# A change to a kernel

A Trainium2 kernel in raw Bass. Each change is traced through the code before it is run; then its result is given, and at the end why.

## The inputs

The reference program's inputs, by name, type and shape:

~~~text
L0_attn_x: float32 [16, 256, 128]
L0_attn_Wq: float32 [128, 128]
L0_attn_Wk: float32 [128, 128]
L0_attn_Wv: float32 [128, 128]
L0_ffn_ln1_w: float32 [128]
L0_ffn_ln1_b: float32 [128]
L0_ffn_ln2_w: float32 [128]
L0_ffn_ln2_b: float32 [128]
L0_ffn_w_qkv: float32 [128, 384]
L0_ffn_b_qkv: float32 [384]
L0_ffn_w_o: float32 [128, 128]
L0_ffn_b_o: float32 [128]
L0_ffn_w_gate: float32 [128, 8]
L0_ffn_w1: float32 [8, 128, 512]
L0_ffn_b1: float32 [8, 512]
L0_ffn_w2: float32 [8, 512, 128]
L0_ffn_b2: float32 [8, 128]
L1_attn_P_q: float32 [16, 128, 64]
L1_attn_P_k: float32 [16, 128, 64]
L1_attn_P_v: float32 [16, 128, 64]
L1_attn_P_o: float32 [16, 128, 64]
L1_ffn_gate_w: float32 [16, 128]
L1_ffn_w1: float32 [16, 128, 256]
L1_ffn_w2: float32 [16, 256, 128]
~~~

## The kernel

This version passes the check below. Parts that the changes do not touch are left out, as marked.

~~~python
from contextlib import ExitStack
import concourse.bass as bass
from concourse import mybir
F32 = mybir.dt.float32
F32R = mybir.dt.float32r
BF16 = mybir.dt.bfloat16
I32 = mybir.dt.int32
U32 = mybir.dt.uint32
ALU = mybir.AluOpType
ACT = mybir.ActivationFunctionType
AX = mybir.AxisListType
ds = bass.ds
P = 128
EPS = 1e-5
NEVER = -1e38
W_LOADS = 17
SEMAPHORES = """
x_loaded w_loaded p_loaded moe_w_loaded ident_zero ident_ready consts_made zero_ready tables_zeroed dve_step
stats_taken spread_ready root_ready xn_ready yn_ready hb_ready
w_turned w_turned_copied pq_turned pq_copied pk_turned pk_copied a_made a_copied po_turned po_copied b1_turned b1_copied
# ... lines 21 to 29 stand in the diff
def build(nc, A, out):
    B, S, D = A["L0_attn_x"].shape
    NT = B * S // P
# ... lines 33 to 38 left out
    JOBS = 2 * B
    DK = A["L1_attn_P_q"].shape[2]
    DV = A["L1_attn_P_v"].shape[2]
    E0, _, F0 = A["L0_ffn_w1"].shape
    E1, _, F1 = A["L1_ffn_w1"].shape
    TOP = 2
    SLOTS = 256
    STEPS0 = NT * P * TOP // SLOTS + E0
    CAP = int(1.25 * NT * P * TOP / E1)
    CT = CAP // P
# ... lines 49 to 54 stand in the diff
        def sb(name, shape, dt=F32, into=ctx):
            return into.enter_context(nc.sbuf_tensor(name, shape, dt))
        s = {n: ctx.enter_context(nc.semaphore(n)) for n in SEMAPHORES}
        rows_sent = [ctx.enter_context(nc.semaphore(f"rows_sent{j}")) for j in range(4)]
        m_sent = [ctx.enter_context(nc.semaphore(f"m_sent{j}")) for j in range(4)]
# ... lines 60 to 66 stand in the diff
        XN = sb("XN", [P, NT, D])
        YN = sb("YN", [P, NT, D])
        HB = sb("HB", [P, NT, D])
# ... lines 70 to 73 left out
        ones = sb("ones", [P, P])
        before = sb("before", [P, P])
# ... lines 76 to 81 left out
        bo = sb("bo", [P, D])
# ... lines 83 to 101 left out
        tw = sb("tw", [P, TOP, NT])
        tmp = sb("tmp", [P, 4, NT])
        slot = sb("slot", [P, TOP, NT])
        slot_to = sb("slot_to", [P, TOP, NT], I32)
        slot_from = sb("slot_from", [P, TOP, NT], I32)
# ... lines 107 to 114 left out
        with ExitStack() as early:
# ... lines 116 to 118 left out
            wg1raw = sb("wg1raw", [E1, D], F32, early)
# ... lines 120 to 124 left out
        with ExitStack() as routing:
            LG = sb("LG", [P, NT, E1], F32, routing)
            OH = sb("OH", [P, TOP, NT, E1], F32, routing)
# ... lines 128 to 136 stand in the diff
            va = [sb(f"va{j}", [P, QT, HEADS, 32], F32, first) for j in range(4)]
            negm = [sb(f"negm{a}", [P, QT, HEADS], F32, first) for a in range(2)]
            mT = [sb(f"mT{a}", [HEADS, S], F32R, first) for a in range(2)]
            probs = sb("probs", [P, 2, 4, S], F32, first)
            ctxT = sb("ctxT", [P, 4, S], F32, first)
            rec = sb("rec", [P, 2 * HEADS], F32, first)
            o = sb("o", [P, QT, D], F32, first)
            oT = sb("oT", [P, S], F32, first)
# ... lines 145 to 156 left out
        ps = ctx.enter_context(nc.psum_tensor("ps", [P, 8, 512], F32))
        ps_s, ps_t, ps_pv, ps_m = ps[:, 0:2, :], ps[:, 2:4, :], ps[:, 4:6, :], ps[:, 6:8, :]
# ... lines 159 to 162 left out
        def _(sp):
# ... lines 164 to 207 left out
            def job(pas, q, j, more=4):
                send_m(q, j + 1)
                if more >= 4:
                    stage(pas, q, j + 4)
                if more >= 3:
                    send_rows(q, j + 3)
# ... lines 214 to 224 left out
            for pas in range(2):
                q0 = half_q * pas
# ... lines 227 to 277 left out
            for j, more in ((5, 2), (6, 1)):
                job(1, JOBS // 4 - 2, j, more)
            sp.wait_ge(s["xn_ready"], 2 * NT)
            def stage1(b, p):
                if not isinstance(b, int):
                    sp.wait_ge(s["u_ready"], 5 * b - 9)
                sp.dma_start(xs[p][:, :, :], XN[:, ds(2 * b, 2), :]).then_inc(xs_staged[p], 16)
            stage1(0, 0)
            stage1(1, 1)
            with sp.Fori(0, BEFORE // 2) as h:
# ... lines 288 to 293 stand in the diff
                sp.dma_start(ex[p]["w1"][:, 0:F1], A["L1_ffn_w1"][ds(e, 1), :, :].rearrange("a d f -> d (a f)")).then_inc(up_in[p], 16)
            def load_w2(e, p):
                sp.dma_start(ex[p]["w2"][:, 0:F1 // P, :], A["L1_ffn_w2"][ds(e, 1), :, :].rearrange("a (f p) d -> p (a f) d", p=P)).then_inc(down_in[p], 16)
            def store_expert(e, p):
                sp.wait_ge(s["e_added"], STEPS0 + e + 1)
                sp.dma_start(yg[1][ds(e * CAP, CAP), :].rearrange("(k p) d -> p k d", p=P), ex[p]["y"][:, :, :]).then_inc(e_stored[p], 16)
# ... lines 300 to 323 left out
        def _(pool):
# ... lines 325 to 338 left out
            pool.memset(ones[:, :], 1.0).then_inc(s["consts_made"], 1)
            pool.iota(revi[:, :], pattern=[[-1, E1]], base=E1, channel_multiplier=0).then_inc(s["consts_made"], 1)
            pool.iota(stepi[:, :], pattern=[[1, STEPS0]], base=0, channel_multiplier=0).then_inc(s["consts_made"], 1)
            pool.iota(dumpi[:, :, :], pattern=[[P * TOP, NT], [1, TOP]], base=ROWS1, channel_multiplier=TOP).then_inc(s["consts_made"], 1)
            pool.iota(capi[:, :], pattern=[[CAP, E1]], base=0, channel_multiplier=0).then_inc(s["consts_made"], 1)
# ... lines 344 to 349 left out
            def scatter(l, rows_of, n):
                t, k = n // TOP, n % TOP
                pool.indirect_dma_start(
                    out=xg[l], out_offset=bass.IndirectOffsetOnAxis(ap=slot_to[:, k, t:t + 1].bitcast(U32), axis=0),
# ... lines 354 to 364 stand in the diff
                scatter(0, YN, n)
            for p in range(2):
# ... lines 367 to 373 stand in the diff
                    pool.wait_ge(s["diag_summed"], n - 1)
                eye = ident[:, :].unsqueeze(1).broadcast_to([P, 4, P])
                pool.tensor_tensor(DG[p][:, 0], EX0[p][:, :, :], eye, ALU.mult).then_inc(s["diag_masked"], 1)
# ... lines 377 to 384 stand in the diff
            m = 0
            for n in range(4 * BEFORE, 4 * B):
                diagonal(n, n % 2)
                if n % 4:
                    for m in range(m, min(m + 4, TOP * NT)):
                        gather(1, m)
                    m += 1
            for m in range(m, TOP * NT):
                gather(1, m)
        @block.scalar
        def _(act):
# ... lines 396 to 416 left out
            def experts():
# ... lines 418 to 426 left out
                act.wait_ge(s["weights_ready"], 1)
# ... lines 428 to 432 left out
            def attention(pas):
                q0 = JOBS // 8 * pas
                def copy_o(n):
                    act.wait_ge(s["ot_turned"], n + 1)
                    act.activation(oT[:, :], ps_m[:, 0, 0:S], ACT.Copy).then_inc(s["ot_copied"], 1)
                def job(n, first=False, new=False):
                    for u in range(UNITS):
                        exps(n, u, new and u < 2)
                        if pas == 0 and not first and u == UNITS - 2:
                            copy_o(n - 1)
                    act.wait_ge(s["pv_done"], 8 * n + 8)
                    if not new:
                        act.wait_ge(s["ct_turned"], n)
                    act.activation(ctxT[:, :, :], ps_pv.rearrange("p b (c q) -> p (b c) q", c=2), ACT.Copy).then_inc(s["ct_copied"], 1)
# ... lines 447 to 452 stand in the diff
                if pas:
                    experts()
                for n in last3:
                    job(n)
                if pas == 0:
                    copy_o(last3[-1])
            def route(l):
                for n in range(NT // 4):
                    act.wait_ge(s["rt_turned"], NT // 4 * l + n + 1)
                    if n >= 2:
                        act.wait_ge(s["rt_logits"], NT // 4 * l + n - 1)
                    if l == 0:
                        act.activation(rT[n % 2][:, :], ps[:, n % 2, :], ACT.Identity, scale=lnw[:, 2:3], bias=lnw[:, 3:4]).then_inc(s["rt_copied"], 1)
                    else:
                        act.activation(rT[n % 2][:, :], ps[:, n % 2, :], ACT.Copy).then_inc(s["rt_copied"], 1)
# ... lines 468 to 475 stand in the diff
            act.wait_ge(s["odds_ready"], 3)
            act.activation(TA[:, :, :], LG[:, :, :], ACT.Exp, scale=-1.0).then_inc(s["odds_ready"], 1)
            def copy_u(b, g):
                if not (isinstance(b, int) and b == 0 and g < 2):
# ... lines 480 to 498 left out
            def sequence(b, p, last=False):
                if not (isinstance(b, int) and b < 2):
                    act.wait_ge(s["share_ready"], b - 1)
                for g in range(4):
                    exps1(b, g, p)
                    if not (last and g >= 2):
                        ahead(b, g)
# ... lines 506 to 525 left out
        def _(dve):
            steps = [0]
            def then(ins):
                steps[0] += 1
                ins.then_inc(s["dve_step"], 1)
                dve.wait_ge(s["dve_step"], steps[0])
            def take_stats(src, t):
                dve.bn_stats(flat(stats[:, ds(t, 1), :]), flat(src[:, ds(t, 1), :])).then_inc(s["stats_taken"], 1)
            def layer_norm(r, src, dst, ready, done, taken=False):
                if not taken:
                    with dve.Fori(0, NT // 8) as h:
                        for k in range(8):
                            take_stats(src, 8 * h + k)
                dve.wait_ge(s["stats_taken"], NT * (r + 1))
                me, mo, ve, vo = (stats[:, :, k] for k in (1, 4, 2, 5))
                dve.tensor_tensor(st[:, 0, :], me, mo, ALU.add).then_inc(s["dve_step"], 1)
                dve.tensor_tensor(st[:, 1, :], me, mo, ALU.subtract).then_inc(s["dve_step"], 1)
                steps[0] += 2
                then(dve.tensor_tensor(st[:, 2, :], ve, vo, ALU.add))
                then(dve.tensor_scalar(st[:, 0, :], st[:, 0, :], 0.5, None, ALU.mult))
                then(dve.scalar_tensor_tensor(out=st[:, 1, :], in0=st[:, 1, :], scalar=0.25, in1=st[:, 1, :], op0=ALU.mult, op1=ALU.mult))
                then(dve.scalar_tensor_tensor(out=st[:, 2, :], in0=st[:, 2, :], scalar=1.0 / D, in1=st[:, 1, :], op0=ALU.mult, op1=ALU.add))
                dve.tensor_scalar(st[:, 3, :], st[:, 2, :], EPS, None, ALU.add).then_inc(s["spread_ready"], 1)
                dve.wait_ge(s["root_ready"], r + 1)
                then(dve.reciprocal(st[:, 5, :], st[:, 4, :]))
                with dve.Fori(0, NT // 8) as h:
                    for k in range(8):
                        t = 8 * h + k
                        dve.tensor_scalar(flat(dst[:, ds(t, 1), :]), flat(src[:, ds(t, 1), :]), st[:, 0, ds(t, 1)], st[:, 5, ds(t, 1)],
                                          ALU.subtract, ALU.mult).then_inc(s[ready], 1)
                dve.wait_ge(s[ready], done)
            dve.wait_ge(s["x_loaded"], 64)
# ... lines 558 to 564 stand in the diff
            dve.tensor_copy(b1T[:, :], ps_pv[:, 1, E1:E1 + E0 * F0 // P]).then_inc(s["w_turned_copied"], 1)
            dve.wait_ge(s["consts_made"], 9)
# ... lines 567 to 569 left out
            def attention(pas):
                q0 = JOBS // 8 * pas
                n0 = 4 * q0
                def turn(n, p, pas=pas):
                    dve.wait_ge(s["xt_turned"], n + 1)
                    if pas == 1:
                        dve.tensor_copy(xT[p][:, :], ps_m[:, 1, 0:S]).then_inc(s["xt_copied"], 1)
                    else:
                        dve.tensor_scalar(xT[p][:, :], ps_m[:, 1, 0:S], lnw[:, 0:1], lnw[:, 1:2], ALU.mult, ALU.add).then_inc(s["xt_copied"], 1)
                def split(n, j, t, pas=pas):
# ... lines 580 to 583 left out
                    if pas == 1:
                        dve.tensor_copy(nat[p][:, hi, :], src).then_inc(s["qk_split"], 1)
                        dve.wait_ge(s["qk_split"], 4 * n + 2 * t + 1)
                        dve.tensor_tensor(nat[p][:, lo, :], src, nat[p][:, hi, :].bitcast(F32), ALU.subtract).then_inc(s["qk_split"], 1)
# ... lines 588 to 607 left out
                def normalise(n):
# ... lines 609 to 611 left out
                    for k in range(QT):
                        wk = ps_m[:, k, :].rearrange("p (c i dg r) -> p c i dg r", c=2, i=4, dg=2)
                        rk = rec[:, 16 * k:16 * k + 16].rearrange("p (c i dg) -> p c i dg", c=2, i=4)
# ... lines 615 to 618 left out
                def add(n):
                    if pas == 0:
                        dve.wait_ge(s["wo_done"], n + 1)
                        h = HB[:, ds(2 * n, 2), :]
                        dve.tensor_tensor(h, ps_m[:, 0, S:2 * S].rearrange("p (k d) -> p k d", k=QT), h, ALU.add).then_inc(s["h_added"], 1)
                        dve.wait_ge(s["h_added"], n + 1)
                        for k in range(QT):
                            take_stats(HB, 2 * n + k)
                    else:
                        dve.wait_ge(s["o_ready"], 4 * n + 4)
                        x = X[:, ds(2 * n - 2 * B, 2), :]
                        dve.tensor_tensor(x, x, o[:, :, :], ALU.add).then_inc(s["x_added"], 1)
                        dve.wait_ge(s["x_added"], n - B + 1)
                if pas == 0:
# ... lines 633 to 637 left out
                    for j in range(2):
                        for u in range(UNITS):
# ... lines 640 to 646 stand in the diff
                        if more >= 2:
# ... lines 648 to 653 stand in the diff
                            if u in (1, 2):
                                split(n + 3, j + 3, u - 1, of)
                            if u == 3:
                                keep_v(n + 3, j + 3, of)
                        if u == 4 and not first:
                            normalise(n - 1)
# ... lines 660 to 671 stand in the diff
                    experts()
                for j in range(1, 4):
                    job(last, j, 3 if pas == 0 else 3 - j)
                normalise(4 * last + 3)
                add(4 * last + 3)
            def experts():
                def turn0(i, p):
# ... lines 679 to 681 left out
                    dve.tensor_scalar(ex[p]["xT"][:, 0:SLOTS], ps[:, 4 + p, 0:SLOTS], lnw[:, 2:3], lnw[:, 3:4], ALU.mult, ALU.add).then_inc(s["e_copied"], 1)
                def add0(i, p, h):
# ... lines 684 to 687 left out
                    dve.tensor_tensor(ex[p]["y"][:, 0:2, :], ps[:, 6 + p, 0:SLOTS].rearrange("p (k d) -> p k d", k=2),
                                      b2all[:, ds(e, 1), :].broadcast_to([P, 2, D]), ALU.add).then_inc(s["e_added"], 1)
# ... lines 690 to 694 left out
                with dve.Fori(1, STEPS0 // 2 - 1) as h:
                    for p in range(2):
                        turn0(2 * h + 2 + p, p)
# ... lines 698 to 720 stand in the diff
                return ap.unsqueeze(2).broadcast_to([P, NT, E])
            def route(l):
                E = (E0, E1)[l]
                r0 = NT // 4 * l
                for n in range(NT // 4):
# ... lines 726 to 826 stand in the diff
                dve.wait_ge(s["u_ready"], 5 * b + 1)
                dve.tensor_copy(xT[p][:, :], ps_s[:, 0, 0:S]).then_inc(s["u_copied"], 1)
            def maxima(b, g):
                n, gp = 4 * b + g, g % 2
                if not (isinstance(n, int) and n < 2):
                    dve.wait_ge(s["exp1_done"], n - 1)
                dve.wait_ge(s["s0_ready"], n + 1)
                dve.tensor_reduce(nm[gp][:, 0, :], ps[:, 2, :].rearrange("p (i k) -> p i k", i=4), AX.X, ALU.max, negate=True).then_inc(s["max0_ready"], 1)
                dve.wait_ge(s["s1_ready"], n + 1)
                dve.tensor_reduce(nm[gp][:, 1, :], ps[:, 3:5, :].rearrange("p b (i k) -> p (b i) k", i=2), AX.X, ALU.max, negate=True).then_inc(s["max1_ready"], 1)
            def diagonal(b, g, p):
                n, gp = 4 * b + g, g % 2
                dve.wait_ge(s["diag_masked"], 2 * n + 2)
                dve.tensor_reduce(num[p][:, :, 4 * g:4 * g + 4], DG[gp][:, :, :, :], AX.X, ALU.add).then_inc(s["diag_summed"], 1)
            def shares(b, p):
# ... lines 842 to 844 left out
                dve.wait_ge(s["rec_done"], JOBS + b + 1)
                dve.tensor_tensor(share[p][:, :, :], share[p][:, :, :], num[p][:, :, :], ALU.mult).then_inc(s["share_ready"], 1)
                dve.wait_ge(s["share_ready"], b + 1)
            def weigh(b, k, p):
                dve.wait_ge(s["v1_ready"], 2 * b + k + 1)
                dve.tensor_tensor(O1[:, :].rearrange("p (h v) -> p h v", h=HEADS), ps[:, 5:7, :].rearrange("p b (h v) -> p (b h) v", v=DV),
                                  share[p][:, k, :].unsqueeze(2).broadcast_to([P, HEADS, DV]), ALU.mult).then_inc(s["o1_ready"], 1)
            def copy_o(b, k):
                dve.wait_ge(s["o1_turned"], 2 * b + k + 1)
                dve.tensor_copy(O1T[:, :, :], ps[:, 5:7, :].rearrange("p b (c t) -> p (b c) t", t=P)).then_inc(s["o1_copied"], 1)
            def add_y(b, k):
                dve.wait_ge(s["y_ready"], 2 * b + k + 1)
                x = flat(X[:, ds(2 * b + k, 1), :])
                dve.tensor_tensor(x, ps[:, 7, 0:D], x, ALU.add).then_inc(s["y_added"], 1)
            def experts1():
                def turn1(e, p):
                    dve.wait_ge(s["e_turned"], STEPS0 + e + 1)
                    dve.tensor_copy(ex[p]["xT"][:, :], ps[:, 0:2, :].rearrange("p b n -> p (b n)")[:, 0:CAP]).then_inc(s["e_copied"], 1)
                def add1(e, p, h):
                    dve.wait_ge(s["e_out"], STEPS0 + e + 1)
                    dve.wait_ge(e_stored[p], 16 * (STEPS0 // 2) + 16 * h)
                    dve.tensor_copy(ex[p]["y"][:, :, :], ps[:, 6:8, :].rearrange("p b (k d) -> p (b k) d", d=D)[:, 0:CT, :]).then_inc(s["e_added"], 1)
                turn1(0, 0)
                with dve.Fori(0, E1 // 2 - 1) as h:
                    for p in range(2):
                        turn1(2 * h + p + 1, 1 - p)
                        add1(2 * h + p, p, h)
# ... lines 872 to 885 stand in the diff
                if nxt:
# ... lines 887 to 917 stand in the diff
                weigh(B - 1, k, 1)
# ... lines 919 to 925 stand in the diff
            pe.wait_ge(s["w_loaded"], 16 * W_LOADS)
            for t in range(3):
                pe.transpose(ps_pv[:, 0, t * D:(t + 1) * D], wraw[:, t, :], ident[:, :])
            pe.transpose(ps_pv[:, 1, 0:E1], wg1raw[:, :], ident[0:E1, 0:E1])
            nb = E0 * F0 // P
            pe.transpose(ps_pv[:, 1, E1:E1 + nb], b1raw[:, :], ident[0:nb, 0:nb]).then_inc(s["w_turned"], 1)
# ... lines 932 to 946 left out
            def attention(pas):
                q0 = JOBS // 8 * pas
                n0 = 4 * q0
# ... lines 950 to 1012 left out
                def projected(n):
                    pe.wait_ge(s["qk_split"], 4 * n)
                    pe.wait_ge(s["v_copied"], 2 * n)
                def job(q, j, more, first=False):
                    n, p = 4 * q + j, j % 2
                    pe.wait_ge(m_sent[j % 4], 64 * (q + j // 4) + 64)
                    if more >= 2:
                        pe.wait_ge(rows_sent[(j + 2) % 4], 256 * (q + (j + 2) // 4) + 256)
                    for u in range(UNITS):
                        scores_t(n, j % 4, u)
                        if more >= 2:
                            scores(n + 2, (j + 2) % 4, u)
                        if u:
                            values(n, j % 4, u - 1)
                        elif not (first and pas == 0):
                            pe.wait_ge(s["ct_copied"], n)
                        if u == 0:
                            if first:
                                projected(n0 + 3)
                            elif pas == 0 and not (isinstance(n, int) and n == 1):
                                pe.wait_ge(s["h_added"], n - 1)
                            elif pas == 1 or not isinstance(n, int):
                                pe.wait_ge(s["o_ready"], 4 * n - 4)
                            if more >= 1:
                                turn_m(n + 1, 1 - p)
                            if more >= 3:
                                turn_x(q, j + 3)
# ... lines 1040 to 1045 stand in the diff
                                pe.wait_ge(s["m_copied"], n + 2 if more >= 1 else n + 1)
                                turn_c(n - 1)
                            if pas == 0 and u == 6:
                                turn_o(n - 1)
                            if pas == 0 and u == 7:
                                output(n - 1)
                    values(n, j % 4, UNITS - 1)
                if pas == 0:
# ... lines 1054 to 1058 left out
                    projected(3)
# ... lines 1060 to 1063 left out
                        if j == 0:
                            turn_m(0, 0)
# ... lines 1066 to 1071 stand in the diff
                n = 4 * last + 1
                if pas:
# ... lines 1074 to 1076 left out
                    projected(2 * B)
# ... lines 1078 to 1082 left out
                if pas == 0:
                    pe.wait_ge(s["h_added"], n)
# ... lines 1085 to 1090 left out
            def experts():
# ... lines 1092 to 1130 left out
                half = STEPS0 // 2 - 1
# ... lines 1132 to 1134 left out
            def route(l):
                E = (E0, E1)[l]
                r0 = NT // 4 * l
                src, ready = ((YN, "yn_ready"), (XN, "xn_ready"))[l]
                def turn_rows(n):
                    pe.wait_ge(s[ready], NT + 4 * n + 4)
                    if n >= 2:
                        pe.wait_ge(s["rt_copied"], r0 + n - 1)
                    for k in range(4):
                        last = pe.transpose(ps[:, n % 2, k * P:(k + 1) * P], src[:, 4 * n + k, :], ident[:, :])
                    last.then_inc(s["rt_turned"], 1)
                turn_rows(0)
                for n in range(NT // 4):
                    if n + 1 < NT // 4:
                        turn_rows(n + 1)
                    pe.wait_ge(s["rt_copied"], r0 + n + 1)
                    if n >= 2:
                        pe.wait_ge(s["rt_kept"], r0 + n - 1)
# ... lines 1153 to 1172 stand in the diff
                pe.wait_ge(xs_staged[p], 16 * (JOBS // 4) + 16 * h + 16)
                for k in range(QT):
# ... lines 1175 to 1181 left out
            def scores1(b, g, p):
# ... lines 1183 to 1187 left out
                pe.matmul(ps[:, 2, :], identb[:, :], tri0[:, :, :], start=False, stop=True).then_inc(s["s0_ready"], 1)
# ... lines 1189 to 1212 left out
            def experts1():
                half = STEPS0 // 2
# ... lines 1215 to 1250 left out
            def sequence(b, p, h_next, prev=True, nxt=True):
                scores1(b, 0, p)
                if prev:
                    values1(b - 1, 0, 1 - p)
                keys(b, 2, p)
                if prev:
                    turn_o(b - 1, 0)
                scores1(b, 1, p)
                if prev:
                    values1(b - 1, 1, 1 - p)
                keys(b, 3, p)
                if prev:
                    output1(b - 1, 0)
                if nxt:
                    turn_x1(b + 1, 1 - p, h_next)
                scores1(b, 2, p)
                if prev:
# ... lines 1268 to 1273 stand in the diff
                if nxt:
                    keys(b + 1, 1, 1 - p)
            turn_x1(0, 0, 0)
# ... lines 1277 to 1282 stand in the diff
            pe.wait_ge(s["u_copied"], 5 * BEFORE + 3)
            pe.wait_ge(s["exp1_done"], 4 * BEFORE)
            pe.wait_ge(s["o1_copied"], 2 * BEFORE - 2)
            pe.wait_ge(s["y_added"], 2 * BEFORE - 2)
            experts1()
            pe.wait_ge(s["e_added"], STEPS0 + E1)
            with pe.Fori(BEFORE // 2, B // 2 - 1) as h:
                sequence(2 * h + 1, 1, h + 1)
# ... lines 1291 to 1314 left out
~~~

## The check

Each version is built for the chip and then run in the instruction-level simulator with its race detector on. The run must end, and the outputs must be finite and agree with the reference within bounds. A version can fail by a data race, a semaphore race, a deadlock, NaN or inf, wrong values, a read of memory that it has not written, or a refusal by the build. The simulator fills memory that was never written with NaN and refuses most reads of bytes that still belong to an earlier tile.

## Change 1, to the kernel above

~~~diff
--- before.py
+++ after.py
@@ -21,9 +21,9 @@
 xt_turned xt_copied qkv_done qk_split v_copied
 s_ready s_reduced m_turned m_copied st_ready exp_done pv_done ct_copied ct_turned rec_done o_ready
 ot_turned ot_copied wo_done h_added x_added rows_init
-rt_turned rt_copied rt_logits rt_kept odds_ready sums_ready slots_ready weights_ready
+rt_turned rt_copied rt_logits rt_kept odds_ready sums_ready sums_kept slots_ready weights_ready
 scattered x_in0 x_in1 up_in0 up_in1 down_in0 down_in1 e_turned e_copied e_hidden e_gelu e_out e_added e_stored0 e_stored1
-gathered0 gathered1 gathered2 gathered3 combined base_added
+combined base_added
 u_ready u_copied s0_ready s1_ready max0_ready max1_ready exp0_done exp1_done diag_masked diag_summed
 share_ready v1_ready o1_ready o1_turned o1_copied y_ready y_added out_sent
 """.split()
@@ -49,6 +49,7 @@
     ROWS0 = STEPS0 * SLOTS
     ROWS1 = E1 * CAP
     HALF = CAP // 2
+    RANKED = 3
     BEFORE = 11
     assert S == 256 and D == P and CAP % P == 0 and F0 == 512 and F1 == 256 and ROWS0 % P == 0
     with ExitStack() as ctx:
@@ -60,7 +61,7 @@
         xs_staged = [ctx.enter_context(nc.semaphore(f"xs_staged{j}")) for j in range(4)]
         x_in, up_in, down_in = ([s[f"{n}{p}"] for p in range(2)] for n in ("x_in", "up_in", "down_in"))
         e_stored = [s["e_stored0"], s["e_stored1"]]
-        gathered = [s[f"gathered{k}"] for k in range(4)]
+        gathered = [ctx.enter_context(nc.semaphore(f"gathered{k}")) for k in range(8)]
         xg = [nc.dram_tensor("xg0", (ROWS0, D), F32).ap(), nc.dram_tensor("xg1", (ROWS1 + NT * P * TOP, D), F32).ap()]
         yg = [nc.dram_tensor("yg0", (ROWS0, D), F32).ap(), nc.dram_tensor("yg1", (ROWS1, D), F32).ap()]
         X = sb("X", [P, NT, D])
@@ -128,9 +129,11 @@
             RK = sb("RK", [P, NT, E1], F32, routing)
             TA = sb("TA", [P, NT, E1], F32, routing)
             TB = sb("TB", [P, NT, E1], F32, routing)
+            inside = sb("inside", [P, NT, E1], F32, routing)
+            total = sb("total", [P, NT, E1], F32, routing)
             rT = [sb(f"rT{p}", [P, 4 * P], F32, routing) for p in range(2)]
         ex = expert_buffers(ctx)
-        got = [sb(f"got{k}", [P, D]) for k in range(4)]
+        got = [sb(f"got{k}", [P, D]) for k in range(8)]
         with ExitStack() as first:
             nat = [sb(f"nat{a}", [P, 4, S], F32R, first) for a in range(2)]
             rows = [sb(f"rows{j}", [P, GROUPS, 2, S], F32R, first) for j in range(4)]
@@ -288,6 +291,7 @@
                 for p in range(2):
                     stage1(2 * h + p + 2, p)
             sp.wait_ge(s["scattered"], 32 * NT * TOP)
+            sp.wait_ge(s["weights_ready"], 2)
             def load_tokens(e, p):
                 sp.dma_start(ex[p]["x"][:, :, :], xg[1][ds(e * CAP, CAP), :].rearrange("(k p) d -> p k d", p=P)).then_inc(x_in[p], 16)
             def load_w1(e, p):
@@ -354,11 +358,16 @@
                     in_=rows_of[:, t, :], in_offset=None).then_inc(s["scattered"], 16)
             def gather(l, n):
                 t, k = n // TOP, n % TOP
-                if n >= 4:
-                    pool.wait_ge(s["combined"], TOP * NT * l + n - 3)
+                if n >= 8:
+                    pool.wait_ge(s["combined"], TOP * NT * l + n - 7)
                 pool.indirect_dma_start(
-                    out=got[n % 4][:, :], out_offset=None, in_=yg[l],
-                    in_offset=bass.IndirectOffsetOnAxis(ap=slot_from[:, k, t:t + 1].bitcast(U32), axis=0)).then_inc(gathered[n % 4], 16)
+                    out=got[n % 8][:, :], out_offset=None, in_=yg[l],
+                    in_offset=bass.IndirectOffsetOnAxis(ap=slot_from[:, k, t:t + 1].bitcast(U32), axis=0)).then_inc(gathered[n % 8], 16)
+            pool.wait_ge(s["xn_ready"], NT)
+            pool.wait_ge(s["w_loaded"], 16 * W_LOADS)
+            pool.tensor_tensor(HB[:, :, :], XN[:, :, :], bo[:, :].unsqueeze(1).broadcast_to([P, NT, D]), ALU.add).then_inc(s["hb_ready"], 1)
+            pool.wait_ge(s["h_added"], B)
+            pool.tensor_tensor(X[:, :, :], X[:, :, :], HB[:, :, :], ALU.add).then_inc(s["base_added"], 1)
             pool.wait_ge(s["tables_zeroed"], 160)
             pool.wait_ge(s["slots_ready"], 1)
             for n in range(TOP * NT):
@@ -367,7 +376,6 @@
                 pool.wait_ge(e_stored[p], 16 * (STEPS0 // 2))
             for n in range(TOP * NT):
                 gather(0, n)
-            pool.wait_ge(s["slots_ready"], 2)
             def diagonal(n, p):
                 pool.wait_ge(s["exp0_done"], n + 1)
                 if not (isinstance(n, int) and n < 2):
@@ -377,8 +385,11 @@
                 pool.wait_ge(s["exp1_done"], n + 1)
                 pool.tensor_tensor(DG[p][:, 1], EX1[p][:, :, P:2 * P], eye, ALU.mult).then_inc(s["diag_masked"], 1)
             for n in range(4 * BEFORE):
+                if n == 4 * RANKED:
+                    pool.wait_ge(s["slots_ready"], 2)
                 diagonal(n, n % 2)
-                for m in range(TOP * n, min(TOP * n + TOP, TOP * NT)):
+                m = n - 4 * RANKED
+                for m in range(max(2 * m, 0), min(max(2 * m + 2, 0), TOP * NT)):
                     scatter(1, XN, m)
             for p in range(2):
                 pool.wait_ge(e_stored[p], 16 * (STEPS0 // 2 + E1 // 2))
@@ -447,6 +458,9 @@
                 n0 = 4 * q0
                 last3 = range(n0 + JOBS // 2 - 3, n0 + JOBS // 2)
                 job(n0, True, pas == 0)
+                if pas:
+                    act.wait_ge(s["odds_ready"], 1)
+                    act.activation(tmp[:, 1, :], tmp[:, 0, :], ACT.Exp).then_inc(s["odds_ready"], 1)
                 with act.Fori(q0, q0 + JOBS // 8 - 1) as q:
                     for j in range(1, 5):
                         job(4 * q + j)
@@ -468,8 +482,6 @@
             attention(0)
             root(2)
             route(0)
-            act.wait_ge(s["odds_ready"], 1)
-            act.activation(tmp[:, 1, :], tmp[:, 0, :], ACT.Exp).then_inc(s["odds_ready"], 1)
             attention(1)
             root(3)
             route(1)
@@ -558,7 +570,6 @@
             layer_norm(0, X, XN, "xn_ready", NT)
             layer_norm(1, XN, YN, "yn_ready", NT)
             dve.wait_ge(s["w_loaded"], 16 * W_LOADS)
-            then(dve.tensor_tensor(HB[:, :, :], XN[:, :, :], bo[:, :].unsqueeze(1).broadcast_to([P, NT, D]), ALU.add))
             dve.wait_ge(s["w_turned"], 1)
             dve.tensor_copy(wqkv[0][:, :, :], ps_pv[:, 0, 0:3 * D].rearrange("p (t e) -> p t e", t=3)).then_inc(s["w_turned_copied"], 1)
             dve.tensor_copy(wg[1][:, :], ps_pv[:, 1, 0:E1]).then_inc(s["w_turned_copied"], 1)
@@ -640,7 +651,7 @@
                             reduce(j, j, u)
                         if j == 0:
                             copy_m(0, 0)
-                def job(q, j, more, first=False):
+                def job(q, j, more, first=False, chain=None, steps_each=0):
                     n, p = 4 * q + j, j % 2
                     of = pas if not isinstance(n, int) else (n + 3) // (JOBS // 2)
                     for u in range(UNITS):
@@ -648,6 +659,8 @@
                             reduce(n + 2, p, u)
                         if more >= 1 and u == 0:
                             copy_m(n + 1, 1 - p)
+                        for _ in range(steps_each):
+                            next(chain, None)
                         if more >= 3:
                             if u == 0:
                                 turn(n + 3, 1 - p, of)
@@ -660,12 +673,20 @@
                             if pas == 1:
                                 add(n - 1)
                         if isinstance(n, int) and n > n0 + JOBS // 2 - 4 and pas == 1 and u % 2:
-                            combine(0, 4 * (n - n0 - JOBS // 2 + 3) + u // 2)
+                            combine(0, 2 * (n - n0 - JOBS // 2 + 3) + u // 4, u // 2 % 2)
                     if pas == 0 and not first:
                         add(n - 1)
                 last = q0 + JOBS // 8 - 1
-                job(q0, 0, 3, True)
-                with dve.Fori(q0, last) as q:
+                chain = ranking(0) if pas else iter(())
+                if pas == 0:
+                    dve.wait_ge(s["hb_ready"], 1)
+                job(q0, 0, 3, True, chain, 3)
+                if pas:
+                    for j in range(1, 5):
+                        job(q0, j, 3, False, chain, 2)
+                    for _ in chain:
+                        pass
+                with dve.Fori(q0 + pas, last) as q:
                     for j in range(1, 5):
                         job(q, j, 3)
                 if pas:
@@ -698,23 +719,21 @@
                         add0(2 * h + p, p, h)
                 add0(STEPS0 - 2, 0, STEPS0 // 2 - 1)
                 add0(STEPS0 - 1, 1, STEPS0 // 2 - 1)
-            def combine(l, h):
+            def combine(l, half, parity):
+                h = 2 * half + parity
                 added, last = (("x_added", h + 1), ("y_added", 2 * h + 2))[l]
                 dve.wait_ge(s[added], last)
                 for n in range(4):
                     t, k = n // 2, n % 2
                     x = flat(X[:, ds(2 * h + t, 1), :])
-                    dve.wait_ge(gathered[n], 16 * (NT // 2 * l + h + 1))
+                    dve.wait_ge(gathered[4 * parity + n], 16 * (NT // 4 * l + half + 1))
                     if k:
                         dve.wait_ge(s["combined"], TOP * NT * l + 4 * h + n)
-                    dve.scalar_tensor_tensor(out=x, in0=got[n][:, :], scalar=tw[:, k, ds(2 * h + t, 1)], in1=x,
+                    dve.scalar_tensor_tensor(out=x, in0=got[4 * parity + n][:, :], scalar=tw[:, k, ds(2 * h + t, 1)], in1=x,
                                              op0=ALU.mult, op1=ALU.add).then_inc(s["combined"], 1)
                     if k and l == 0:
                         dve.wait_ge(s["combined"], 4 * h + n + 1)
                         take_stats(X, 2 * h + t)
-            attention(0)
-            dve.wait_ge(s["h_added"], B)
-            layer_norm(2, HB, YN, "yn_ready", 2 * NT, taken=True)
             def all_tiles(ap):
                 return ap.unsqueeze(1).broadcast_to([P, NT, ap.shape[-1]])
             def all_experts(ap, E):
@@ -726,101 +745,158 @@
                     dve.wait_ge(s["rt_logits"], r0 + n + 1)
                     dve.tensor_copy(LG[:, 4 * n:4 * n + 4, 0:E], ps[:, 2 + n % 2, 0:4 * E].rearrange("p (k e) -> p k e", k=4)).then_inc(s["rt_kept"], 1)
                 dve.wait_ge(s["rt_kept"], r0 + NT // 4)
+                if l == 1:
+                    dve.tensor_copy(tmp[:, 0, :], LG[:, :, 0]).then_inc(s["odds_ready"], 1)
+            def ranking(l):
+                E = (E0, E1)[l]
                 lg, ta, tb, rk = (t[:, :, 0:E] for t in (LG, TA, TB, RK))
                 revb = all_tiles(rev[:, E1 - E:E1])
                 if l == 1:
-                    dve.tensor_copy(tmp[:, 0, :], LG[:, :, 0]).then_inc(s["odds_ready"], 1)
                     dve.wait_ge(s["odds_ready"], 4)
                     then(dve.tensor_scalar(tb, ta, 1.0, None, ALU.add))
+                    yield
                     then(dve.reciprocal(lg, tb))
+                    yield
                 for k in range(TOP):
                     then(dve.tensor_reduce(top[:, k, :], lg, AX.X, ALU.max))
+                    yield
                     then(dve.tensor_tensor(ta, lg, all_experts(top[:, k, :], E), ALU.is_equal))
+                    yield
                     then(dve.tensor_tensor(ta, ta, revb, ALU.mult))
+                    yield
                     then(dve.tensor_reduce(tj[:, k, :], ta, AX.X, ALU.max))
+                    yield
                     then(dve.tensor_tensor(OH[:, k, :, 0:E], revb, all_experts(tj[:, k, :], E), ALU.is_equal))
+                    yield
                     if k == 0:
                         then(dve.tensor_scalar(ta, OH[:, 0, :, 0:E], -1.0, 1.0, ALU.mult, ALU.add))
+                        yield
                         then(dve.tensor_tensor(lg, lg, ta, ALU.mult))
+                        yield
                         then(dve.scalar_tensor_tensor(out=lg, in0=OH[:, 0, :, 0:E], scalar=-3e38, in1=lg, op0=ALU.mult, op1=ALU.add))
+                        yield
                 if l == 0:
                     dve.tensor_tensor(tmp[:, 0, :], top[:, 1, :], top[:, 0, :], ALU.subtract).then_inc(s["odds_ready"], 1)
                 dve.tensor_tensor(rk, OH[:, 0, :, 0:E], OH[:, 1, :, 0:E], ALU.add).then_inc(s["sums_ready"], 1)
+                yield
                 dve.wait_ge(s["sums_ready"], 2 * l + 2)
-                within = ps[:, 4, 0:NT * E].rearrange("p (t e) -> p t e", e=E)
-                total = ps[:, 5, 0:NT * E].rearrange("p (t e) -> p t e", e=E)
-                then(dve.tensor_copy(ta, total))
+                tot, own = total[:, :, 0:E], inside[:, :, 0:E]
+                at = (ps_m[:, 0, 0:NT * E], ps_m[:, 0, NT * E:2 * NT * E]) if l == 0 else (ps[:, 5, :], ps[:, 6, :])
+                then(dve.tensor_copy(own, at[0].rearrange("p (t e) -> p t e", e=E)))
+                yield
+                then(dve.tensor_copy(tot, at[1].rearrange("p (t e) -> p t e", e=E)))
+                yield
+                dve.tensor_copy(ta, tot).then_inc(s["sums_kept"], 1)
+                dve.wait_ge(s["sums_kept"], l + 1)
                 a, b = ta, tb
                 k = 1
                 while k < NT:
                     dve.tensor_copy(b[:, 0:k, :], a[:, 0:k, :]).then_inc(s["dve_step"], 1)
                     steps[0] += 1
                     then(dve.tensor_tensor(b[:, k:NT, :], a[:, k:NT, :], a[:, 0:NT - k, :], ALU.add))
+                    yield
                     a, b, k = b, a, 2 * k
-                then(dve.tensor_tensor(b, a, total, ALU.subtract))
-                then(dve.tensor_tensor(rk, within, b, ALU.add))
+                then(dve.tensor_tensor(b, a, tot, ALU.subtract))
+                yield
+                then(dve.tensor_tensor(rk, own, b, ALU.add))
+                yield
                 if l == 0:
                     then(dve.tensor_scalar(cnt[:, 0, :], a[:, NT - 1, :], float(SLOTS - 1), None, ALU.add))
+                    yield
                     then(dve.tensor_copy(cnti[:, :], cnt[:, 0, :]))
+                    yield
                     then(dve.tensor_scalar(cnti[:, :], cnti[:, :], SLOTS.bit_length() - 1, None, ALU.logical_shift_right))
+                    yield
                     then(dve.tensor_copy(cnt[:, 1, :], cnti[:, :]))
+                    yield
                     then(dve.tensor_copy(cnt[:, 2, :], cnt[:, 1, :]))
+                    yield
                     x, y, k = 2, 3, 1
                     while k < E:
                         then(dve.tensor_copy(cnt[:, y, 0:k], cnt[:, x, 0:k]))
+                        yield
                         then(dve.tensor_tensor(cnt[:, y, k:E], cnt[:, x, k:E], cnt[:, x, 0:E - k], ALU.add))
+                        yield
                         x, y, k = y, x, 2 * k
                     for e in range(E):
                         if e == 0:
                             then(dve.tensor_scalar(emapf[:, :], stepf[:, :], cnt[:, x, 0:1], None, ALU.is_ge))
+                            yield
                         else:
                             then(dve.scalar_tensor_tensor(out=emapf[:, :], in0=stepf[:, :], scalar=cnt[:, x, e:e + 1], in1=emapf[:, :],
                                                           op0=ALU.is_ge, op1=ALU.add))
+                            yield
                     then(dve.tensor_scalar(emap[:, :], emapf[:, :], float(E - 1), None, ALU.min))
+                    yield
                     then(dve.tensor_tensor(cnt[:, y, :], cnt[:, x, :], cnt[:, 1, :], ALU.subtract))
+                    yield
                     then(dve.tensor_scalar(cnt[:, y, :], cnt[:, y, :], float(SLOTS), None, ALU.mult))
+                    yield
                     then(dve.tensor_tensor(rk, rk, all_tiles(cnt[:, y, :]), ALU.add))
+                    yield
                 else:
                     then(dve.tensor_scalar(tb if a is ta else ta, rk, float(CAP), None, ALU.is_lt))
+                    yield
                     ok = tb if a is ta else ta
                     spare = a
                     then(dve.tensor_tensor(rk, rk, all_tiles(capb[:, :]), ALU.add))
+                    yield
                 for k in range(TOP):
                     w = tb if l == 0 else spare
                     then(dve.tensor_tensor(w, OH[:, k, :, 0:E], rk, ALU.mult))
+                    yield
                     then(dve.tensor_reduce(slot[:, k, :], w, AX.X, ALU.add))
+                    yield
                     if l == 1:
                         then(dve.tensor_tensor(w, OH[:, k, :, 0:E], ok, ALU.mult))
+                        yield
                         then(dve.tensor_reduce(tj[:, k, :], w, AX.X, ALU.add))
+                        yield
                         then(dve.tensor_tensor(tmp[:, 2, :], slot[:, k, :], dump[:, :, k], ALU.subtract))
+                        yield
                         then(dve.tensor_tensor(tmp[:, 2, :], tmp[:, 2, :], tj[:, k, :], ALU.mult))
+                        yield
                         then(dve.tensor_tensor(tmp[:, 2, :], tmp[:, 2, :], dump[:, :, k], ALU.add))
+                        yield
                         then(dve.tensor_copy(slot_to[:, k, :], tmp[:, 2, :]))
+                        yield
                         then(dve.tensor_tensor(slot[:, k, :], slot[:, k, :], tj[:, k, :], ALU.mult))
+                        yield
                     else:
                         then(dve.tensor_copy(slot_to[:, k, :], slot[:, k, :]))
+                        yield
                     then(dve.tensor_copy(slot_from[:, k, :], slot[:, k, :]))
+                    yield
                 dve.tensor_copy(tmp[:, 3, :], top[:, 0, :]).then_inc(s["slots_ready"], 1)
                 if l == 0:
                     dve.wait_ge(s["odds_ready"], 2)
                     then(dve.tensor_scalar(tmp[:, 2, :], tmp[:, 1, :], 1.0, None, ALU.add))
+                    yield
                     then(dve.reciprocal(tw[:, 0, :], tmp[:, 2, :]))
+                    yield
                     then(dve.tensor_tensor(tw[:, 1, :], tw[:, 0, :], tmp[:, 1, :], ALU.mult))
+                    yield
                 else:
                     then(dve.tensor_tensor(tmp[:, 1, :], top[:, 0, :], top[:, 1, :], ALU.add))
+                    yield
                     then(dve.tensor_scalar(tmp[:, 1, :], tmp[:, 1, :], 1e-6, None, ALU.add))
+                    yield
                     then(dve.reciprocal(tmp[:, 2, :], tmp[:, 1, :]))
+                    yield
                     for k in range(TOP):
                         then(dve.tensor_tensor(tw[:, k, :], top[:, k, :], tmp[:, 2, :], ALU.mult))
+                        yield
                         then(dve.tensor_tensor(tw[:, k, :], tw[:, k, :], tj[:, k, :], ALU.mult))
+                        yield
                 then(dve.tensor_copy(tmp[:, 0, :], tw[:, 0, :]))
+                yield
                 dve.tensor_copy(tmp[:, 1, :], tw[:, 1, :]).then_inc(s["weights_ready"], 1)
                 dve.wait_ge(s["weights_ready"], l + 1)
             route(0)
-            then(dve.tensor_tensor(X[:, :, :], X[:, :, :], HB[:, :, :], ALU.add))
+            dve.wait_ge(s["base_added"], 1)
             attention(1)
             for h in range(12, NT // 2):
-                combine(0, h)
+                combine(0, h // 2, h % 2)
             layer_norm(3, X, XN, "xn_ready", 2 * NT, taken=True)
             route(1)
             def turn_l1(b, p):
@@ -872,14 +948,19 @@
                 turn1(E1 - 1, 1)
                 add1(E1 - 2, 0, E1 // 2 - 1)
                 add1(E1 - 1, 1, E1 // 2 - 1)
-            def sequence(b, p, prev=True, nxt=True, pair=None):
+            def sequence(b, p, prev=True, nxt=True, pair=None, chain=None, steps_each=0):
+                def rank():
+                    for _ in range(steps_each):
+                        next(chain, None)
                 maxima(b, 0)
+                rank()
                 if prev:
                     diagonal(b - 1, 3, 1 - p)
                     shares(b - 1, 1 - p)
                     weigh(b - 1, 0, 1 - p)
                     copy_o(b - 1, 0)
                 maxima(b, 1)
+                rank()
                 if prev:
                     weigh(b - 1, 1, 1 - p)
                     add_y(b - 1, 0)
@@ -887,31 +968,37 @@
                     turn_l1(b + 1, 1 - p)
                 diagonal(b, 0, p)
                 if pair is not None:
-                    combine(1, pair)
+                    combine(1, *pair)
                 maxima(b, 2)
+                rank()
                 if prev:
                     copy_o(b - 1, 1)
                 diagonal(b, 1, p)
                 if pair is not None:
-                    combine(1, pair + 1)
+                    combine(1, pair[0] + pair[1], 1 - pair[1])
                 maxima(b, 3)
+                rank()
                 if prev:
                     add_y(b - 1, 1)
                 diagonal(b, 2, p)
                 if pair is not None and nxt:
-                    combine(1, pair + 2)
+                    combine(1, pair[0] + 1, pair[1])
             turn_l1(0, 0)
-            sequence(0, 0, prev=False)
-            with dve.Fori(0, BEFORE // 2) as h:
+            chain = ranking(1)
+            sequence(0, 0, prev=False, chain=chain, steps_each=6)
+            for b in range(1, RANKED):
+                sequence(b, b % 2, chain=chain, steps_each=6)
+            for _ in chain:
+                pass
+            with dve.Fori(RANKED // 2, BEFORE // 2) as h:
                 for p in (1, 0):
                     sequence(2 * h + 2 - p, p)
             experts1()
             with dve.Fori(BEFORE // 2, B // 2 - 1) as h:
-                for p in (1, 0):
-                    b = 2 * h + 2 - p
-                    sequence(b, p, pair=3 * b - 3 * BEFORE)
+                sequence(2 * h + 1, 1, pair=(3 * h - 3 * (BEFORE // 2), 0))
+                sequence(2 * h + 2, 0, pair=(3 * h - 3 * (BEFORE // 2) + 1, 1))
             pair = 3 * (B - 1 - BEFORE)
-            sequence(B - 1, 1, nxt=False, pair=pair)
+            sequence(B - 1, 1, nxt=False, pair=(pair // 2, 0))
             diagonal(B - 1, 3, 1)
             shares(B - 1, 1)
             for k in range(QT):
@@ -919,7 +1006,7 @@
                 copy_o(B - 1, k)
                 add_y(B - 1, k)
             for h in range(pair + 2, NT // 2):
-                combine(1, h)
+                combine(1, h // 2, h % 2)
         @block.tensor
         def _(pe):
             pe.wait_ge(s["ident_ready"], 1)
@@ -1040,6 +1127,9 @@
                         if u == 1 and more >= 3:
                             pe.wait_ge(s["m_copied"], n + 2)
                             project(q, j + 3)
+                        if u == 5 and first and pas == 1:
+                            projected(n + 4)
+                            sums(0, ps_m[:, 0, 0:NT * E0], ps_m[:, 0, NT * E0:2 * NT * E0])
                         if not first:
                             if u == 4:
                                 projected(n + 4 if more >= 3 else 2 * B)
@@ -1066,6 +1156,8 @@
                 last = q0 + JOBS // 8 - 1
                 pe.wait_ge(s["m_copied"], n0 + 1)
                 job(q0, 0, 3, True)
+                if pas:
+                    pe.wait_ge(s["sums_kept"], 1)
                 with pe.Fori(q0, last) as q:
                     for j in range(1, 5):
                         job(q, j, 3)
@@ -1153,20 +1245,20 @@
                     for k in range(4):
                         last = pe.matmul(ps[:, 2 + n % 2, k * E:(k + 1) * E], rT[n % 2][:, k * P:(k + 1) * P], wg[l][:, :], start=True, stop=True)
                     last.then_inc(s["rt_logits"], 1)
+                pe.wait_ge(s["rt_kept"], r0 + NT // 4)
+            def sums(l, inside_at, total_at):
                 pe.wait_ge(s["sums_ready"], 2 * l + 1)
-                chosen = RK[:, :, 0:E]
-                pe.matmul(ps[:, 4, 0:NT * E], before[:, :], chosen, start=True, stop=True)
-                pe.matmul(ps[:, 5, 0:NT * E], ones[:, :], chosen, start=True, stop=True).then_inc(s["sums_ready"], 1)
+                chosen = RK[:, :, 0:(E0, E1)[l]]
+                pe.matmul(inside_at, before[:, :], chosen, start=True, stop=True)
+                pe.matmul(total_at, ones[:, :], chosen, start=True, stop=True).then_inc(s["sums_ready"], 1)
             pe.wait_ge(s["rows_init"], 12)
             attention(0)
             pe.wait_ge(s["h_added"], B)
             pe.wait_ge(s["consts_made"], 9)
             route(0)
-            pe.wait_ge(s["slots_ready"], 1)
             attention(1)
             pe.wait_ge(s["x_added"], B)
             route(1)
-            pe.wait_ge(s["slots_ready"], 2)
             def turn_x1(b, p, h):
                 if not (isinstance(b, int) and b == 0):
                     pe.wait_ge(s["u_copied"], 5 * b)
@@ -1268,6 +1360,8 @@
                     turn_o(b - 1, 1)
                 if nxt:
                     keys(b + 1, 0, 1 - p)
+                if isinstance(b, int) and b == 0:
+                    sums(1, ps[:, 5, 0:NT * E1], ps[:, 6, 0:NT * E1])
                 scores1(b, 3, p)
                 if prev:
                     output1(b - 1, 1)
@@ -1277,6 +1371,7 @@
             keys(0, 0, 0)
             keys(0, 1, 0)
             sequence(0, 0, 0, prev=False)
+            pe.wait_ge(s["sums_kept"], 2)
             with pe.Fori(0, BEFORE // 2) as h:
                 sequence(2 * h + 1, 1, h + 1)
                 sequence(2 * h + 2, 0, h + 1)
~~~

### Trace

1. Hunks in order.
 - Semaphores: `sums_kept` is added; `gathered0..3` become eight named `gathered{k}`. `RANKED = 3`.
 - SBUF: `inside` and `total` [P, NT, E1] are added in `routing`; `got` goes from 4 to 8 tiles.
 - SP waits `weights_ready` 2 before the layer 1 expert loads.
 - Pool: `gather` works modulo 8; Pool now writes `HB` (`hb_ready`) and `X + HB` (`base_added`); layer 1 scatters move to n ≥ 12.
 - ACT: the Exp on `tmp[:, 0]` moves into `attention(1)`.
 - DVE: the HB add goes; `job` gets `chain` and `steps_each`; one q trip is peeled when `pas` is 1; `combine` takes (half, parity); three lines after `combine` go; `route` splits into `route` and the generator `ranking`; `sequence` gets `chain`.
 - PE: `sums` is called from `job(q0)` of pass 1 and from `sequence(0)`; waits on `sums_kept` are added; waits on `slots_ready` go.

2. Sizes. `range(12, NT // 2)`, `pair = 3 * (B - 1 - BEFORE)` and the tail from `pair + 2` fit B = 16, NT = 32, JOBS = 32. The layer 0 sums occupy `NT * E0` columns twice in `ps_m[:, 0, :]`, so E0 = 8 fits one bank of 512. E1 = 16 gives CAP = 640 and 512 columns per layer 1 sum, one bank each. SBUF grows by 2 KiB for `got`, and by 4 KiB in `routing` if that scope sets the peak. The total cannot be formed from the printed lines.

3. Gathers and `combine`. Gather n uses tile n % 8 and from n = 8 waits `combined` ≥ n - 7, which is the combine of n - 8. Combine (half, parity) handles h = 2·half + parity, so gathers 4h..4h+3, tiles 4·parity + n. The wait is 16·(8l + half + 1), since each tile gets 64/8 = 8 gathers per layer. For l = 0, half = 0, that is 16; for half = 7, 128; layer 1 begins at 144. Counts agree. In pass 1, u = 1, 3, 5, 7 give (0,0), (0,1), (1,0), (1,1) and the last trip ends at h = 11, after which the tail starts at 12. Layer 1: trip h = 5 gives (0,0), (0,1), (1,0), then (1,1), (2,0), (2,1); no index is skipped. This part closes.

4. Pool's HB add. It reads `XN` after `pool.wait_ge(s["xn_ready"], NT)`, which counts the 32 normalising writes on DVE, and `bo` after `w_loaded` at 16 * 17. Operands are SBUF fp32; the Trainium skill forbids Pool only PSUM (PSUM page). DVE's `layer_norm(1, XN, YN, ...)` only reads `XN`, so the overlap is read against read. The consumer is `add`, under `if pas == 0: dve.wait_ge(s["hb_ready"], 1)` inside `attention(pas)`.

5. The next Pool lines are `pool.wait_ge(s["h_added"], B)` and the add into `X`. Who increments `h_added`? Only DVE's `add(n)` with `pas == 0`: `dve.tensor_tensor(h, ps_m[:, 0, S:2 * S]..., h, ALU.add).then_inc(s["h_added"], 1)`. That runs only inside `attention(0)` on DVE. So where does DVE call `attention(0)`?

6. The old calls are `attention(0)`, `dve.wait_ge(s["h_added"], B)` and `layer_norm(2, HB, YN, "yn_ready", 2 * NT, taken=True)`, placed directly after `combine`. All three carry a minus sign in the hunk at 698. The later hunk on the DVE block ends with `route(0)`, `dve.wait_ge(s["base_added"], 1)`, `attention(1)`. No plus line anywhere restores a DVE `attention(0)`. Could an unseen line hold it? Hunk 698,23 → 719,21 ends at offset 19, and the next starts at 726 → 745, the same offset; lines 721 to 725 between them are printed and hold only the body of `all_experts` and the head of `route`. The lines left out before `def attention` cannot call it. The removal is real.

7. DVE's stream is therefore: layer norms 0 and 1, the copies from `w_turned`, then `route(0)`. Its first wait there is `dve.wait_ge(s["rt_logits"], r0 + n + 1)`, that is `rt_logits` ≥ 1. PE increments `rt_logits` first in its own `route(0)`, which stands after `attention(0)` and `pe.wait_ge(s["h_added"], B)`, B = 16.

8. Can PE get that far? PE's `attention(0)` is still called. It meets `projected(3)`, with `pe.wait_ge(s["qk_split"], 12)` and `pe.wait_ge(s["v_copied"], 6)`. `qk_split` is raised by DVE's `split`, called from within `attention` only. Since DVE sits in `route(0)`, `qk_split` stays at 0. Even past that, `h_added` stays 0 against 16. PE waits on DVE and DVE waits on PE.

9. Do the other queues break the cycle? Pool waits for `h_added` 16. ACT's `attention(0)` needs `pv_done` from PE. SP's row staging stands in lines left out, but no SP line can run DVE's missing copies. `base_added`, which DVE waits for later, also depends on `h_added`. None supplies the missing increment.

10. `yn_ready`, counted separately: PE's `turn_rows` in `route(0)` waits `NT + 4 * n + 4`, and the removed `layer_norm(2)` was what carried `yn_ready` from 32 to 64. It is now stuck at 32 against 36, so `route(0)` would block even if attention were passed. ACT's `root(2)` also loses the statistics that this call supplied.

11. Remaining places, briefly. `ranking(0)` is created only when `pas` is 1, after its definition, so no name is missing at build time. In pass 1, PE calls `sums` at u == 5 after `projected(n + 4)`; DVE issues three chain steps per u, and whatever the chain leaves drains through `for _ in chain` before the loop at `q0 + pas`. PE then waits `sums_kept` 1 before bank 6 is reused in its loop. In `sequence(0)` banks 5 and 6 are written before `prev` work exists, and `sums_kept` 2 is awaited before the next trip. None of this is reached. Before the stall only the HB add is new, ordered in step 4, so no earlier race or unwritten read shows.

12. Weighing: the deleted DVE `attention(0)` and `layer_norm(2)` leave `qk_split`, `h_added` and `yn_ready` short on every schedule. Nothing printed points to an earlier refusal by the build. The forecast is a deadlock, met in the first attention pass with DVE held at `rt_logits`.

Verdict before the run: it deadlocks (chance of passing: 3 in 100).

### Result

The version deadlocked.

~~~text
DeadlockException: Deadlock detected!
simulate(): machine quiescent with 32 timeline(s) still parked — deadlock:
  core 0 I-1248: parked on SemWait { wait: SyncWait { sync_type: semaphore, id: 147, ant_name: Some("h_added"), wait_mode: sem_ge_imm, wait_value: Some(16), wait_reg: None }, receive_overhead_ns: 35 }
  core 0 I-2471: parked on SemWait { wait: SyncWait { sync_type: semaphore, id: 137, ant_name: Some("st_ready"), wait_mode: sem_ge_imm, wait_value: Some(1), wait_reg: None }, receive_overhead_ns: 8 }
  core 0 I-4657: parked on SemWait { wait: SyncWait { sync_type: semaphore, id: 152, ant_name: Some("rt_logits"), wait_mode: sem_ge_imm, wait_value: Some(1), wait_reg: None }, receive_overhead_ns: 7 }
[cut]
~~~

## Trying a fix

Steps 6 to 8 found it. DVE stands at `rt_logits` 1 in `route(0)`; ACT's `st_ready` 1 fits its first pass; `h_added` 16 is `B`, most likely Pool's wait. The rest is cut. DVE needs its three deleted calls back, after the definitions and before `route(0)`.

~~~diff
--- before.py
+++ after.py
@@ -893,4 +893,7 @@
                 dve.tensor_copy(tmp[:, 1, :], tw[:, 1, :]).then_inc(s["weights_ready"], 1)
                 dve.wait_ge(s["weights_ready"], l + 1)
+            attention(0)
+            dve.wait_ge(s["h_added"], B)
+            layer_norm(2, HB, YN, "yn_ready", 2 * NT, taken=True)
             route(0)
             dve.wait_ge(s["base_added"], 1)
~~~

`attention(0)` raises `qk_split` and brings `h_added` to 16, and the norm brings `yn_ready` to 64, so PE reaches `rt_logits` and Pool its base add. No semaphore or space is added. The risk is what the stall hid: ranking now runs inside attention, and its `routing` tiles share space with expert buffers whose layer 0 loads are not all printed. The printed waits for the chain, `sums_kept` and `gathered` close, which favours a pass. Chance of passing: 77 in 100.

The patched version passed the check.

The run confirms that the stall is gone and that no second fault hid behind it in the simulator; the patched version was not run on a chip. The patch cures the fault and gives up nothing: the Pool adds, the ranking inside attention and the eight gather tiles stay. "ACT's `st_ready` 1" rests on left-out lines, since no printed line waits on `st_ready`; the Pool reading is marked as likely.

## Why change 1 failed

The deciding rule comes from the code: a wait for a count is met only if its increments are issued, and no reordering of ready work can supply one that is missing. Before the change, the three calls stood on the Vector engine ahead of `route(0)`. A chip would hang as well: the Trainium skill's page on debugging hangs names unsatisfiable semaphore waits as a usual cause.

The trace in hindsight. The forecast was right. Step 6 decided it: no plus line restores the call, and the equal offset of 19 excludes a hidden one between the two hunks. The later hunk does not end with `attention(1)`, as that step says; it runs on through `route(1)`, and nothing in it calls `attention(0)`. Steps 7 and 8 close the cycle.

The 16 in the message agrees with step 2's B. Step 8's stall point at `projected(3)` is not shown by the message, and left-out lines may stop the Tensor engine earlier.

Step 10's remark on `root(2)` is imprecise: with `taken=True` the removed call takes no statistics, which `add` does through `take_stats`, but computes `st[:, 3, :]` from them and raises `spread_ready`. What `root(2)` itself reads stands in left-out lines.

Step 11's three chain steps per u hold for `job(q0, 0, 3, True, chain, 3)` alone; the step leaves out the four jobs after it, which issue two per u before `for _ in chain`. This does not touch the verdict.

The patched version's pass answers the space doubt of step 2 for the build.

To carry over. When a change moves or splits a block of one engine's stream, list each call that the minus lines remove and find it among the plus lines; for any that is missing, list the semaphores it raised and the waits, on any engine, that need them.
